# A change to a kernel

A Trainium2 kernel in raw Bass. Each change is traced through the code before it is run; then its result is given, and at the end why.

## The inputs

The reference program's inputs, by name, type and shape:

~~~text
x: float32 [4, 256, 128]
ctx_1024: float32 [4, 256, 128]
g_xattn: float32 [1]
g_ffn: float32 [1]
L0_ffn_router_w: float32 [8, 128]
L0_ffn_actor_w1: float32 [50, 128]
L0_ffn_actor_b1: float32 [50]
L0_ffn_actor_w2: float32 [6, 50]
L0_ffn_actor_b2: float32 [6]
L0_ffn_gate_w: float32 [8, 336, 128]
L0_ffn_up_w: float32 [8, 336, 128]
L0_ffn_down_w: float32 [8, 128, 336]
~~~

## The kernel

This version passes the check below. Parts that the changes do not touch are left out, as marked.

~~~python
from contextlib import ExitStack
import concourse.bass as bass
from concourse import mybir
BATCH, ROWS, DIM = 4, 256, 128
EXPERTS, INNER, MAX_K, ACTOR = 8, 336, 6, 50
P = 128
TILES = BATCH * ROWS // P
HALVES = ROWS // P
DIRS = 2
PROBLEMS = DIRS * BATCH
LANE_COLS = 32
LANES = ROWS // LANE_COLS
QUAD = 32
QUADS = P // QUAD
PAIR = PROBLEMS // QUADS
LAG = 2
GROUP = 8
RING = 4 * GROUP
SKEW = LAG * (LANES - 1)
STEPS = P + SKEW
GROUPS = -(-STEPS // GROUP)
FIRST_TURN = 7
BLOCK = 8
BLOCKS = P // BLOCK
CHUNK_ENDS = [64, 112, 128]
CHUNKS = len(CHUNK_ENDS)
SLOT = QUAD // PAIR
D_PROBLEM = ROWS * P
D_SIZE = PROBLEMS * D_PROBLEM
M_PAD = 16
M_ROW = 2 * (M_PAD + P + 16)
M_LANE = LANE_COLS * M_ROW - 2 * LAG
M_PROBLEM = LANES * M_LANE
M_SIZE = PROBLEMS * M_PROBLEM + 2 * M_ROW
SUB = 112
SUBS = INNER // SUB
HALF_TOKENS = BATCH * P
FAR = 1e30
LABEL = 1.0 / 1024
ACTOR_PAD = 64
TURN_BANK = [7, 3]
MAP_BANKS = 6
DOWN_LAG = 3
POOL_LOWS = 8
SCALE_FIRST = (0, HALVES * EXPERTS - 2)
UNITS = HALVES * EXPERTS
V_TOTAL = UNITS * SUBS
V_SCORES = 7
def v_wide(u):
    return max(SUBS * u + DOWN_LAG + 1, V_SCORES + 1 + u)
def v_scale(u):
    if u == UNITS - 2:
        return V_TOTAL - 1
    return max(SUBS * u + DOWN_LAG + 3, V_SCORES + 2 + u)
def v_part(h):
    return v_scale((h + 1) * EXPERTS - 2) + (2 if h == HALVES - 1 else 3)
def v_turn(h):
    return v_scale((h + 1) * EXPERTS - 1) + (0 if h == HALVES - 1 else 2)
def adds(u):
    return u - u // EXPERTS - (u + 1) // EXPERTS
C_IDENT, C_DIAG, C_BATCH, C_EARLIER, C_ORDER, C_FIRST, C_MINE, C_PICK, C_LANE = 0, 128, 144, 272, 336, 344, 345, 349, 357
C_TURN = C_LANE + 12 * LANES
C_WIDTH = C_TURN + P
H_IDENT, H_LABEL, H_TWICE, H_TWICE2, H_TWICE4 = 0, 128, 384, 640, 896
H_WIDTH = 1152
def build(nc, x_tok, ctx_t, ctx_blk, gates, w_gate, w_up, w_down, w_router, w_a1, b_a1, w_a2, b_a2,
          const32, const16, const_meet, dist_dram, mask_dram, out):
    F32, F16, F32R = mybir.dt.float32, mybir.dt.float16, mybir.dt.float32r
    ALU, ACT, AX = mybir.AluOpType, mybir.ActivationFunctionType, mybir.AxisListType
    with ExitStack() as stack:
        def sb(name, shape, dtype=F32):
            return stack.enter_context(nc.sbuf_tensor(name, shape, dtype))
        def sem(name):
            return stack.enter_context(nc.semaphore(name))
        x = sb("x", [P, TILES, DIM])
        c32 = sb("c32", [P, C_WIDTH])
        c16 = sb("c16", [P, H_WIDTH], F16)
# ... lines 78 to 92 left out
        with nc.sbuf_tensor("gu_w", [P, EXPERTS, 2, INNER], F32) as gu_w, \
                nc.sbuf_tensor("dn_w", [SUB, EXPERTS, SUBS * DIM], F32) as dn_w:
# ... lines 95 to 103 left out
        alignment = ExitStack()
        def sb(name, shape, dtype=F32):
            return alignment.enter_context(nc.sbuf_tensor(name, shape, dtype))
        KT = sb("KT", [P, HALVES, PROBLEMS, P, 2], F16)
        ctxb = sb("ctxb", [P, BLOCK, DIM])
        ctx_part = sb("ctx_part", [P, BLOCK, DIM], F32R)
        ctx_hi = sb("ctx_hi", [P, BLOCK, BATCH, DIM], F32R)
        ctx_lo = sb("ctx_lo", [P, BLOCK, BATCH, DIM], F32R)
        early = ExitStack()
        def sb(name, shape, dtype=F32):
            return early.enter_context(nc.sbuf_tensor(name, shape, dtype))
        ctxT = sb("ctxT", [P, BATCH * ROWS])
        ctxsq = sb("ctxsq", [P, BATCH * ROWS])
        xnT = sb("xnT", [P, DIRS, TILES * P])
        DT = sb("DT", [P, HALVES * DIRS, BATCH, P])
        Dk = sb("Dk", [P, LANE_COLS, STEPS])
        ring = sb("ring", [P, RING, LANE_COLS + 1])
        mring = sb("mring", [P, RING, LANE_COLS])
        minus = sb("minus", [P, P])
        K = sb("K", [P, LANE_COLS, STEPS + 2, 2], F16)
        cheapest = sb("cheapest", [PROBLEMS, 1])
        top_place = sb("top_place", [PROBLEMS, 1])
        early.close()
        def sb(name, shape, dtype=F32):
            return alignment.enter_context(nc.sbuf_tensor(name, shape, dtype))
        notleft = sb("notleft", [P, BLOCK, ROWS], F16)
        up = sb("up", [P, BLOCK, ROWS], F16)
        exit2 = sb("exit2", [P, BLOCK, ROWS], F16)
        upsum = sb("upsum", [P, BLOCK, ROWS], F16)
        lab = sb("lab", [P, 2, ROWS + 1], F16)
        lab_t = sb("lab_t", [P, ROWS], F16)
        lab_e = sb("lab_e", [P, ROWS], F16)
# ... lines 136 to 143 left out
        def sb(name, shape, dtype=F32):
            return stack.enter_context(nc.sbuf_tensor(name, shape, dtype))
# ... lines 146 to 170 left out
        bank = [stack.enter_context(nc.psum_tensor(f"bank{i}", [P, 512], F32)) for i in range(8)]
        x_in, ctx_in, c32_in, c16_in, ctxb_in = map(sem, ("x_in", "ctx_in", "c32_in", "c16_in", "ctxb_in"))
        gates_in, weights_in, router_in = map(sem, ("gates_in", "weights_in", "router_in"))
        cleared = sem("cleared")
        ring_clear = sem("ring_clear")
        dve_step = sem("dve_step")
# ... lines 177 to 182 left out
        dot_psum, sqdist_ready, dist_ready = map(sem, ("dot_psum", "sqdist_ready", "dist_ready"))
        dist_stored = [sem(f"dist_stored_{h}") for h in range(HALVES)]
        lane_in = [sem(f"lane_in_{lane}") for lane in range(LANES)]
        turned_ready = sem("turned_ready")
        bb_psum, table_in, ends_psum, met, traced_ready = map(sem, ("bb_psum", "table_in", "ends_psum", "met", "traced_ready"))
        masks_stored = sem("masks_stored")
        sweep = sem("sweep")
        diff_ready = sem("diff_ready")
        signs_ready = sem("signs_ready")
        masks_moved = sem("masks_moved")
        w_hi_ready, w_lo_ready = sem("w_hi_ready"), sem("w_lo_ready")
        masks_psum, notleft_ready, up_ready, exit_ready = map(sem, ("masks_psum", "notleft_ready", "up_ready", "exit_ready"))
        up_label_ready, upsum_ready = sem("up_label_ready"), sem("upsum_ready")
        labels_ready, map_psum, entries_ready = map(sem, ("labels_ready", "map_psum", "entries_ready"))
# ... lines 197 to 212 left out
        stack.enter_context(nc.allow_non_contiguous_dma(reason="single columns of small operands"))
        block = stack.enter_context(nc.Block())
        ident = c32[:, C_IDENT:C_IDENT + P]
        ident16 = c16[:, H_IDENT:H_IDENT + P]
        def half16(t, at):
            return t[:, at:at + ROWS]
        def map_at(i):
            return bank[i // 2 % MAP_BANKS][0:PROBLEMS, (i % 2) * ROWS:(i % 2 + 1) * ROWS]
        units = [(h, e) for h in range(HALVES) for e in range(EXPERTS)]
        def low_operands(v):
            slot = v % (2 * SUBS)
            return dict(out=act_lo[:, slot, :], in0=act[:, v % 2, :], in1=act_hi[:, slot, :].bitcast(F32), op=ALU.subtract)
        def low_made(v):
            return (pool_low_ready, v + 1) if v < POOL_LOWS else (act_lo_ready, v + 1 - POOL_LOWS)
        def dist_at(g, c, i):
            return g * D_PROBLEM + c * P + i
        def dist_store(part):
            h, direction = part // DIRS, part % DIRS
            dst = bass.AP(dist_dram.tensor, dist_at(direction * BATCH, h * P, 0), [[P, P], [D_PROBLEM, BATCH], [1, P]])
            return dst, DT[:, part, :, :]
        def lanes_load(lane):
            src = bass.AP(dist_dram.tensor, dist_at(0, lane * LANE_COLS, 0), [[D_PROBLEM, PROBLEMS], [P, LANE_COLS], [1, P]])
            return Dk[lane:P:SLOT, :, LAG * lane:LAG * lane + P], src
        def group_len(group):
            return min(GROUP, STEPS - group * GROUP)
        def chunk_steps(chunk):
            groups_to = [0] + [-(-(end + SKEW) // GROUP) for end in CHUNK_ENDS]
            sent, upto = [0 if not g else min(g * GROUP, STEPS) + 1 for g in groups_to[chunk:chunk + 2]]
            return sent, upto, groups_to[chunk + 1]
        def mask_at(g, c, row):
            return g * M_PROBLEM + c * M_ROW + 2 * (M_PAD + row)
        def mask_store(chunk, g):
            sent, upto, _ = chunk_steps(chunk)
            dst = bass.AP(mask_dram.tensor, mask_at(g, 0, sent - 1),
                          [[M_LANE, LANES], [M_ROW, LANE_COLS], [1, 2 * (upto - sent)]])
            return dst, K[g * SLOT:g * SLOT + LANES, :, sent:upto, :].rearrange("c j t m -> c j (t m)")
        def mask_load(chunk, h):
            begin, end = ([0] + CHUNK_ENDS)[chunk:chunk + 2]
            src = bass.AP(mask_dram.tensor, mask_at(0, h * P, begin),
                          [[M_ROW, P], [M_PROBLEM, PROBLEMS], [1, 2 * (end - begin)]])
            return KT[:, h, :, begin:end, :].rearrange("p g t m -> p g (t m)"), src
        meeting = slice(0, PROBLEMS)
        place, place_label = xnT[meeting, 0, 0:2 * ROWS], xnT[meeting, 0, 2 * ROWS:4 * ROWS]
        is_best, total = ctxsq[meeting, 0:2 * ROWS], ctxsq[meeting, 2 * ROWS:4 * ROWS]
        ranked, ends = xnT[meeting, 1, 0:2 * ROWS], xnT[meeting, 1, 2 * ROWS:3 * ROWS]
        def last_row(lane):
            return (P - 1 + LAG * lane) % RING
        @block.sync
        def _(sp):
            sp.dma_start(x[:], x_tok).then_inc(x_in, 16)
            sp.dma_start(c32[:], const32).then_inc(c32_in, 16)
            sp.dma_start(gin[:], gates).then_inc(gates_in, 16)
# ... lines 265 to 273 left out
            for lane in range(LANES):
                sp.wait_ge(lane_in[lane], 16)
            sp.dma_start(c16[:], const16).then_inc(c16_in, 16)
            sp.dma_start(ctxb[:], ctx_blk).then_inc(ctxb_in, 16)
            sp.dma_start(gu_w[:, :, 0, :], w_gate).then_inc(weights_in, 16)
            sp.dma_start(gu_w[:, :, 1, :], w_up).then_inc(weights_in, 16)
            sp.dma_start(dn_w[:], w_down).then_inc(weights_in, 16)
            for dst, src in ((wr[:], w_router), (wa1[:], w_a1), (ba1[:], b_a1), (wa2[0:ACTOR, :], w_a2),
                             (wa2[ACTOR:ACTOR + 1, :], b_a2)):
                sp.dma_start(dst, src).then_inc(router_in, 16)
            for chunk in range(CHUNKS):
                groups = chunk_steps(chunk)[2]
                sp.wait_ge(signs_ready, 2 * groups)
                for g in range(PROBLEMS):
                    sp.dma_start(*mask_store(chunk, g)).then_inc(masks_stored, 16)
                sp.wait_ge(masks_stored, 16 * PROBLEMS * (chunk + 1))
                for h in range(HALVES):
                    sp.dma_start(*mask_load(chunk, h)).then_inc(masks_moved, 16)
            for h in range(HALVES):
                sp.wait_ge(result_ready, h + 1)
                sp.dma_start(out[:, h], result[:, h * BATCH:(h + 1) * BATCH, :]).then_inc(out_done, 16)
            sp.wait_ge(out_done, 16 * HALVES)
        @block.gpsimd
        def _(pool):
            nc.gpsimd.memset(warm_in[:], 0.0).then_inc(warm_clear, 1)
            nc.gpsimd.memset(warm_w[:], 0.0).then_inc(warm_clear, 1)
            nc.gpsimd.memset(ones[:], 1.0).then_inc(cleared, 1)
            nc.gpsimd.memset(Dk[:], FAR).then_inc(cleared, 1)
            nc.gpsimd.memset(K[:, :, 0:2, :], 0.0).then_inc(cleared, 1)
            pool.wait_ge(ctx_hi_ready, 1)
            nc.gpsimd.tensor_tensor(out=ctxb[:], in0=ctxb[:], in1=ctx_part[:].bitcast(F32), op=ALU.subtract)\
                .then_inc(ctx_low, 1)
            for k in range(EXPERTS):
                pool.wait_ge(w_hi_ready, 2 * (k + 1))
                nc.gpsimd.tensor_tensor(out=gu_lo[:, k], in0=gu_w[:, k], in1=gu_hi[:, k].bitcast(F32), op=ALU.subtract)\
                    .then_inc(w_lo_ready, 1)
                nc.gpsimd.tensor_tensor(out=dn_lo[:, k], in0=dn_w[:, k], in1=dn_hi[:, k].bitcast(F32), op=ALU.subtract)\
                    .then_inc(w_lo_ready, 1)
            pool.wait_ge(up_label_ready, 1)
            pool.wait_ge(c16_in, 16)
            pool.wait_ge(labels_ready, 1)
            nc.gpsimd.tensor_tensor(out=upsum[:], in0=upsum[:],
                                    in1=half16(c16, H_TWICE2).unsqueeze(1).to_broadcast([P, BLOCK, ROWS]),
                                    op=ALU.add).then_inc(upsum_ready, 1)
            pool.wait_ge(upsum_ready, 1)
            pool.wait_ge(notleft_ready, BLOCK // 2)
            nc.gpsimd.tensor_tensor(out=exit2[:], in0=upsum[:], in1=notleft[:], op=ALU.mult).then_inc(exit_ready, 1)
            pool.wait_ge(x1_ready, HALVES)
            nc.gpsimd.memset(actor[32:ACTOR_PAD, :], 1.0).then_inc(actor_ones, 1)
            def add_expert(u):
                h, e = units[u]
                if 0 < e < EXPERTS - 1:
                    pool.wait_ge(pool_low_ready, min(v_scale(u) + 2, POOL_LOWS))
                    pool.wait_ge(scaled_ready, u + 1)
                    if e > 1:
                        pool.wait_ge(acc_ready, adds(u) - 1)
                    nc.gpsimd.tensor_tensor(out=acc[:, h], in0=acc[:, h], in1=scaled[:, u % 2], op=ALU.add)\
                        .then_inc(acc_ready, 1)
# ... lines 332 to 349 left out
        def _(sc):
# ... lines 351 to 360 left out
            for h in range(HALVES):
                sc.wait_ge(xnT_psum, BATCH * (h + 1))
                if h:
                    sc.wait_ge(turned_ready, 1)
                nc.scalar.activation(xnT[:, 0, h * 512:(h + 1) * 512], bank[h][:], ACT.Copy, scale=-2.0).then_inc(xnT_ready, 1)
            for part in range(HALVES * DIRS):
                sc.wait_ge(sqdist_ready, BATCH * (part + 1))
                nc.scalar.activation(DT[:, part], DT[:, part], ACT.Sqrt).then_inc(dist_ready, 1)
            def sign_group(group):
                n, t = group_len(group), group * GROUP
                sc.wait_ge(diff_ready, 2 * (group + 1))
                for plane in range(2):
                    nc.scalar.activation(K[:, :, t + 1 + plane:t + 1 + plane + n, plane], bank[group % 4][:, plane * ROWS:plane * ROWS + n * LANE_COLS].rearrange("p (t j) -> p j t", t=n),
                                         ACT.Sign).then_inc(signs_ready, 1)
            def expert_highs(k):
                sc.wait_ge(weights_in, 48)
                nc.scalar.activation(gu_hi[:, k], gu_w[:, k], ACT.Copy).then_inc(w_hi_ready, 1)
                nc.scalar.activation(dn_hi[:, k], dn_w[:, k], ACT.Copy).then_inc(w_hi_ready, 1)
            nc.scalar.activation(minus[:], ident, ACT.Copy, scale=-1.0).then_inc(minus_ready, 1)
            sc.wait_ge(cleared, 3)
            for group in range(FIRST_TURN):
                sign_group(group)
# ... lines 383 to 400 left out
            for b in range(BATCH):
                nc.scalar.activation(ctx_lo[:, :, b, :], ctxb[:], ACT.Copy,
                                     scale=c32[:, C_MINE + b:C_MINE + b + 1]).then_inc(ctx_lo_ready, 1)
            for pr in range(BLOCK // 2):
                sc.wait_ge(masks_psum, 2 * (pr + 1))
                src = bank[4 + pr][:].bitcast(F16)[:, 0:2 * ROWS].rearrange("p (r j) -> p r j", r=2)
                nc.scalar.activation(up[:, 2 * pr:2 * pr + 2, :], src, ACT.Relu).then_inc(up_ready, 1)
            sc.wait_ge(up_ready, BLOCK // 2)
            nc.scalar.activation(upsum[:], up[:], ACT.Copy, scale=LABEL).then_inc(up_label_ready, 1)
            for r in range(BLOCK - 1, -1, -1):
                sc.wait_ge(traced_ready, BLOCK - r)
                nc.scalar.activation(path[0:P // 2, r, :], traced[0:P // 2, r, :], ACT.Copy).then_inc(path_ready, 1)
                nc.scalar.activation(path[P // 2:P, r, :], traced[P // 2:P, r, ::-1], ACT.Copy).then_inc(path_ready, 1)
            def roots(h):
                tiles = slice(h * BATCH, (h + 1) * BATCH)
                sc.wait_ge(var2_ready, h + 1)
                nc.scalar.activation(std[:, tiles], var[:, tiles], ACT.Sqrt).then_inc(std2_ready, 1)
            def high_tokens(h):
                sc.wait_ge(xT_psum, h + 1)
                nc.scalar.activation(xT_hi[:, h * 512:(h + 1) * 512], bank[6 + h][:], ACT.Copy).then_inc(xT_hi_ready, 1)
            def whole_tokens(h):
                sc.wait_ge(xT_lo_ready, h + 1)
                nc.scalar.activation(xT[:, h * 512:(h + 1) * 512], bank[6 + h][:], ACT.Copy).then_inc(xT_ready, 1)
# ... lines 424 to 430 left out
            def silu_tile(v):
                sc.wait_ge(gu_psum, v + 1)
                if v >= 2:
                    sc.wait_ge(act_ready, v - 1)
                nc.scalar.activation(silu[:, v % 2, :], bank[v % 2][0:SUB, :], ACT.Silu).then_inc(silu_ready, 1)
            def high_part(v):
                sc.wait_ge(act_ready, v + 1)
                if v >= 2 * SUBS:
                    sc.wait_ge(down_psum, v - 2 * SUBS + 1)
                nc.scalar.activation(act_hi[:, v % (2 * SUBS), :], act[:, v % 2, :], ACT.Copy).then_inc(act_hi_ready, 1)
# ... lines 441 to 466 left out
        def _(dve):
            steps = [0]
            def link(ins):
                steps[0] += 1
                ins.then_inc(dve_step, 1)
                dve.wait_ge(dve_step, steps[0])
            def moments(src, tiles, var_sem):
                for n in tiles:
                    nc.vector.bn_stats(stats[:, n, :], src[:, n, :]).then_inc(dve_step, 1)
                steps[0] += len(tiles)
                dve.wait_ge(dve_step, steps[0])
                for n in tiles:
                    nc.vector.bn_aggr(mv[:, n, :], stats[:, n, :]).then_inc(dve_step, 1)
                steps[0] += len(tiles)
                dve.wait_ge(dve_step, steps[0])
                own = slice(tiles[0], tiles[-1] + 1)
                nc.vector.tensor_scalar(var[:, own], mv[:, own, 1], 1e-5, None, ALU.add).then_inc(var_sem, 1)
            def normed(src, tiles, out_sem):
                own = slice(tiles[0], tiles[-1] + 1)
                link(nc.vector.reciprocal(rstd[:, own], std[:, own]))
                if out_sem is xn_ready:
                    link(nc.vector.tensor_tensor(out=square[:], in0=rstd[:], in1=rstd[:], op=ALU.mult))
                    nc.vector.scalar_tensor_tensor(out=bb[:], in0=mv[:, :, 1], scalar=float(DIM), in1=square[:],
                                                   op0=ALU.mult, op1=ALU.mult).then_inc(bb_ready, 1)
                for n in tiles:
                    nc.vector.tensor_scalar(xn[:, n, :], src[:, n, :], mv[:, n, 0:1], rstd[:, n:n + 1],
                                            ALU.subtract, ALU.mult).then_inc(out_sem, 1)
# ... lines 494 to 552 left out
            nc.vector.scalar_tensor_tensor(out=ranked, in0=place, scalar=top_place[:, 0:1],
                                           in1=place_label, op0=ALU.is_equal, op1=ALU.mult,
                                           accum_out=entry[:, BLOCKS - 1:BLOCKS]).then_inc(met, 1)
            dve.wait_ge(met, 1)
            dve.wait_ge(w_lo_ready, 2 * EXPERTS)
            link(nc.vector.memset(lab[:, :, 0:1], 0.0))
            dve.wait_ge(c16_in, 16)
            link(nc.vector.tensor_copy(lab[:, 0, 1:ROWS + 1], half16(c16, H_LABEL)))
            def not_left(pr):
                dve.wait_ge(masks_psum, 2 * (pr + 1))
                src = bank[pr][:].bitcast(F16)[:, 0:2 * ROWS].rearrange("p (r j) -> p r j", r=2)
                nc.vector.tensor_scalar(notleft[:, 2 * pr:2 * pr + 2, :], src, 0.0, None, ALU.is_ge)\
                    .then_inc(notleft_ready, 1)
            not_left(0)
            for r in range(BLOCK):
                src, dst = lab[:, r % 2], lab[:, (r + 1) % 2]
                dve.wait_ge(up_ready, r // 2 + 1)
                nc.vector.tensor_tensor(out=lab_t[:], in0=src[:, 1:ROWS + 1], in1=up[:, r, :], op=ALU.min)\
                  .then_inc(dve_step, 1)
                if r % 2 and r < BLOCK - 1:
                    not_left(r // 2 + 1)
                steps[0] += 1
                dve.wait_ge(dve_step, steps[0])
                link(nc.vector.tensor_tensor(out=lab_e[:], in0=lab_t[:], in1=src[:, 0:ROWS], op=ALU.max))
                dve.wait_ge(notleft_ready, r // 2 + 1)
                scan = nc.vector.tensor_tensor_scan(out=dst[:, 1:ROWS + 1], data0=notleft[:, r, :], data1=lab_e[:],
                                                    initial=0.0, op0=ALU.max, op1=ALU.min)
                if r < BLOCK - 1:
                    link(scan)
                else:
                    scan.then_inc(labels_ready, 1)
            for k in range(BLOCKS - 1, 0, -1):
                i = BLOCKS - 1 - k
                dve.wait_ge(map_psum, min(i // 2 * 2 + 2, BLOCKS - 1))
                if k < BLOCKS - 1:
                    dve.wait_ge(entries_ready, BLOCKS - 1 - k)
# ... lines 589 to 597 left out
            def path_row(r):
                nc.vector.scalar_tensor_tensor(out=traced[:, r, :], in0=half16(c16, H_TWICE4), scalar=q[:, r:r + 1],
                                               in1=within[:, r, :], op0=ALU.is_gt, op1=ALU.mult).then_inc(traced_ready, 1)
# ... lines 601 to 611 left out
            def residual(h):
                tiles = slice(h * BATCH, (h + 1) * BATCH)
                dve.wait_ge(attn_psum, h + 1)
                nc.vector.scalar_tensor_tensor(out=x1[:, tiles, :], in0=bank[h][:].rearrange("p (b d) -> p b d", b=BATCH),
                                               scalar=tg[:, 0:1], in1=x[:, tiles, :], op0=ALU.mult, op1=ALU.add)\
                    .then_inc(x1_ready, 1)
            def low_tokens(h):
                dve.wait_ge(xT_hi_ready, h + 1)
                nc.vector.tensor_tensor(out=xT_lo[:, h * 512:(h + 1) * 512], in0=bank[6 + h][:],
                                        in1=xT_hi[:, h * 512:(h + 1) * 512].bitcast(F32), op=ALU.subtract)\
                    .then_inc(xT_lo_ready, 1)
# ... lines 623 to 635 left out
            def wide(a, n):
                return a.unsqueeze(2).to_broadcast([P, TILES, n])
            top, total_prob, inv, best, where, spare = tile1
            def largest():
                dve.wait_ge(router_psum, 1)
                link(nc.vector.tensor_copy(logit[:], bank[6][:, 0:64].rearrange("p (n e) -> p n e", n=TILES)))
                link(nc.vector.tensor_reduce(out=top[:], in_=logit[:], axis=AX.X, op=ALU.max))
                nc.vector.tensor_tensor(out=shifted[:], in0=logit[:], in1=wide(top[:], EXPERTS), op=ALU.subtract)\
                    .then_inc(shifted_ready, 1)
            def rank_equal():
                mine = logit[:].unsqueeze(3).to_broadcast([P, TILES, EXPERTS, EXPERTS])
                others = logit[:].unsqueeze(2).to_broadcast([P, TILES, EXPERTS, EXPERTS])
                earlier = c32[:, C_EARLIER:C_EARLIER + 64].rearrange("p (e o) -> p e o", e=EXPERTS)
                link(nc.vector.tensor_tensor(out=pair[:], in0=others, in1=mine, op=ALU.is_equal))
                link(nc.vector.tensor_tensor(out=pair[:], in0=pair[:],
                                             in1=earlier.unsqueeze(1).to_broadcast([P, TILES, EXPERTS, EXPERTS]),
                                             op=ALU.mult))
            def rank_larger():
                mine = logit[:].unsqueeze(3).to_broadcast([P, TILES, EXPERTS, EXPERTS])
                others = logit[:].unsqueeze(2).to_broadcast([P, TILES, EXPERTS, EXPERTS])
                link(nc.vector.tensor_tensor(out=pair2[:], in0=others, in1=mine, op=ALU.is_gt))
                link(nc.vector.tensor_tensor(out=pair[:], in0=pair[:], in1=pair2[:], op=ALU.add))
                link(nc.vector.tensor_reduce(out=rank[:], in_=pair[:], axis=AX.X, op=ALU.add))
            def counts():
                dve.wait_ge(choice_psum, 1)
                link(nc.vector.tensor_scalar(choice[:], bank[7][:, 0:64].rearrange("p (n e) -> p n e", n=TILES)[:, :, 0:MAX_K],
                                             -30.0, 30.0, ALU.max, ALU.min))
                link(nc.vector.tensor_reduce(out=best[:], in_=choice[:], axis=AX.X, op=ALU.max))
                link(nc.vector.tensor_tensor(out=first[:], in0=choice[:], in1=wide(best[:], MAX_K), op=ALU.is_equal))
                order = c32[:, C_ORDER:C_ORDER + MAX_K].unsqueeze(1).to_broadcast([P, TILES, MAX_K])
                link(nc.vector.tensor_tensor(out=first[:], in0=first[:], in1=order, op=ALU.mult))
                link(nc.vector.tensor_reduce(out=where[:], in_=first[:], axis=AX.X, op=ALU.max))
                link(nc.vector.tensor_tensor(out=rank[:], in0=rank[:], in1=wide(where[:], EXPERTS), op=ALU.add))
                link(nc.vector.tensor_scalar(rank[:], rank[:], MAX_K + 1.0, tg[:, 1:2], ALU.is_lt, ALU.mult))
            def scores():
                dve.wait_ge(exp_ready, 1)
                link(nc.vector.tensor_reduce(out=total_prob[:], in_=prob[:], axis=AX.X, op=ALU.add))
                link(nc.vector.reciprocal(inv[:], total_prob[:]))
                link(nc.vector.tensor_tensor(out=prob[:], in0=prob[:], in1=wide(inv[:], EXPERTS), op=ALU.mult))
                link(nc.vector.tensor_tensor(out=prob[:], in0=prob[:], in1=rank[:], op=ALU.mult))
                link(nc.vector.tensor_copy(score_r[:], prob[:]))
                link(nc.vector.tensor_copy(score2[:, :, 0:EXPERTS], score_r[:].bitcast(F32)))
                nc.vector.tensor_tensor(out=score2[:, :, EXPERTS:2 * EXPERTS], in0=prob[:], in1=score_r[:].bitcast(F32),
                                        op=ALU.subtract).then_inc(score_ready, 1)
            def product(v):
                dve.wait_ge(silu_ready, v + 1)
                if v >= 2:
                    dve.wait_ge(act_hi_ready, v - 1)
                    dve.wait_ge(*low_made(v - 2))
                nc.vector.tensor_tensor(out=act[:, v % 2, :], in0=silu[:, v % 2, :], in1=bank[2 + v % 2][0:SUB, :],
                                        op=ALU.mult).then_inc(act_ready, 1)
            def low_part(v):
                dve.wait_ge(act_ready, v + 1)
                dve.wait_ge(act_hi_ready, v + 1)
                dve.wait_ge(down_psum, v - 2 * SUBS + 1)
                nc.vector.tensor_tensor(**low_operands(v)).then_inc(act_lo_ready, 1)
# ... lines 692 to 702 left out
            def finish(h, last):
                tiles = slice(h * BATCH, (h + 1) * BATCH)
                if last:
                    dve.wait_ge(last_psum, h + 1)
                    dve.wait_ge(partial_ready, h + 1)
                else:
                    dve.wait_ge(acc_psum, h + 1)
                nc.vector.tensor_tensor(out=result[:, tiles, :], in0=bank[TURN_BANK[h] if last else 7][:].rearrange("p (b d) -> p b d", b=BATCH),
                                        in1=(result if last else x1)[:, tiles, :], op=ALU.add)\
                    .then_inc(result_ready if last else partial_ready, 1)
# ... lines 713 to 739 left out
        def _(pe):
            mm = nc.tensor.matmul
            def warm_up(count, at=0):
                for _ in range(count):
                    last = mm(bank[at][:], warm_w[:], warm_in[:], start=True, stop=True)
                last.then_inc(warm, 1)
# ... lines 746 to 769 left out
            def group_diffs(group):
                s, n = group * GROUP % RING, group_len(group)
                pe.wait_ge(sweep, 3 * (group * GROUP + n))
                if group >= 4:
                    pe.wait_ge(signs_ready, 2 * (group - 3))
                left = ring[:, s:s + n, 0:LANE_COLS]
                for plane, other in enumerate((mring[:, s:s + n, :], ring[:, s:s + n, 1:LANE_COLS + 1])):
                    dst = bank[group % 4][:, plane * ROWS:plane * ROWS + n * LANE_COLS]
                    mm(dst, ident, left, start=True, stop=False)
                    mm(dst, minus[:], other, start=False, stop=True).then_inc(diff_ready, 1)
# ... lines 780 to 785 left out
            for part in range(2):
                for lane in range(LANES):
# ... lines 788 to 790 left out
                    mm(bank[5][0:PROBLEMS, at:at + LANE_COLS], picked, row[:, LANE_COLS:0:-1] if part else row[:, 1:LANE_COLS + 1],
                       start=True, stop=True).then_inc(ends_psum, 1)
            pe.wait_ge(warm, 1)
            pe.wait_ge(signs_ready, 2 * GROUPS)
            warm_up(16)
            pe.wait_ge(met, 1)
            pe.wait_ge(c16_in, 16)
            pe.wait_ge(masks_moved, 16 * HALVES * CHUNKS)
            pe.wait_ge(sqdist_ready, DIRS * TILES)
            for r in range(BLOCK):
                for plane in range(2):
                    for h in range(HALVES):
                        at = (r % 2) * ROWS + h * P
                        src = KT[:, h].rearrange("p g (k r) m -> p (g k) r m", r=BLOCK)[:, :, r, plane]
                        last = nc.tensor.transpose(bank[plane * 4 + r // 2][:].bitcast(F16)[:, at:at + P], src, ident16)
                last.then_inc(masks_psum, 1)
            pe.wait_ge(labels_ready, 1)
            pe.wait_ge(up_ready, BLOCK // 2)
            for k in range(BLOCKS - 1, 0, -1):
                i = BLOCKS - 1 - k
                if i % 2 == 0 and i >= 2 * MAP_BANKS:
                    pe.wait_ge(entries_ready, i - 2 * MAP_BANKS + 2)
                mm(map_at(i), ident16[:, k::BLOCKS], lab[:, 0, 1:ROWS + 1], start=True, stop=True).then_inc(map_psum, 1)
            pe.wait_ge(entries_ready, BLOCKS - 9)
            warm_up(8, 7)
            pe.wait_ge(entries_ready, BLOCKS - 1)
            pe.wait_ge(gate_ready, 1)
            mm(bank[6][:, 0:BLOCKS], c32[0:PROBLEMS, C_BATCH:C_BATCH + P], entry[:], start=True, stop=True)\
                .then_inc(entry_psum, 1)
            warm_up(9, 7)
            pe.wait_ge(ctx_hi_ready, 1 + BATCH)
            pe.wait_ge(ctx_lo_ready, BATCH)
            pe.wait_ge(up_ready, BLOCK // 2)
            pe.wait_ge(notleft_ready, BLOCK // 2)
            for i, r in enumerate(range(BLOCK - 1, -1, -1)):
                pe.wait_ge(path_ready, 2 * (i + 1))
                for h in range(HALVES):
# ... lines 828 to 830 left out
                    if i == BLOCK - 1:
                        last.then_inc(attn_psum, 1)
            warm_up(14, 7)
            def turn_tokens(h):
                for b in range(BATCH):
                    pe.wait_ge(xn2_ready, h * BATCH + b + 1)
                    last = nc.tensor.transpose(bank[6 + h][:, b * P:(b + 1) * P], xn[:, h * BATCH + b, :], ident)
                last.then_inc(xT_psum, 1)
            turn_tokens(0)
            warm_up(8, 7)
            def split_mm(dst, w_hi, w_lo, a_hi, a_lo, start, stop):
                mm(dst, w_hi, a_hi, start=start, stop=False)
                mm(dst, w_hi, a_lo, start=False, stop=False)
                return mm(dst, w_lo, a_hi, start=False, stop=stop)
# ... lines 845 to 858 left out
            def down(v):
                u, m = v // SUBS, v % SUBS
                h, e = units[u]
                pe.wait_ge(act_hi_ready, v + 1)
                pe.wait_ge(*low_made(v))
                if m == 0 and u >= 2:
                    pe.wait_ge(scaled_ready, u - 1)
                slot, col = v % (2 * SUBS), slice(m * DIM, (m + 1) * DIM)
                split_mm(bank[4 + u % 2][:], dn_hi[:, e, col], dn_lo[:, e, col], act_hi[:, slot, :], act_lo[:, slot, :],
                         m == 0, m == SUBS - 1).then_inc(down_psum, 1)
            def router_actor():
                pe.wait_ge(router_in, 80)
                for h in range(HALVES):
                    pe.wait_ge(xT_ready, h + 1)
                    mm(bank[4 + h][0:ACTOR, :], wa1[:], xT[:, h * 512:(h + 1) * 512], start=True, stop=True)\
                        .then_inc(actor_psum, 1)
                    for n in range(h * BATCH, (h + 1) * BATCH):
                        last = mm(bank[6][:, n * EXPERTS:(n + 1) * EXPERTS], xT[:, n * P:(n + 1) * P], wr[:],
                                  start=True, stop=True)
                last.then_inc(router_psum, 1)
            def choices():
                pe.wait_ge(actor_ready, HALVES)
                for n in range(TILES):
                    dst = bank[7][:, n * EXPERTS:n * EXPERTS + MAX_K]
                    last = mm(dst, actor[0:ACTOR + 1, n * P:(n + 1) * P], wa2[:], start=True, stop=True)
                last.then_inc(choice_psum, 1)
            pe.wait_ge(w_lo_ready, 2 * EXPERTS)
            for v in range(v_turn(HALVES - 1) + 1):
# ... lines 887 to 915 left out
                for h in range(HALVES):
# ... lines 917 to 923 left out
                    if v == v_turn(h):
# ... lines 925 to 930 left out
                        for b in range(BATCH):
                            last = nc.tensor.transpose(bank[TURN_BANK[h]][:, b * P:(b + 1) * P], scaled[:, u % 2, b * P:(b + 1) * P], ident)
                        last.then_inc(last_psum, 1)
def constants():
    import numpy as np
    c32 = np.zeros((P, C_WIDTH), np.float32)
    p = np.arange(P)
    c32[p, C_IDENT + p] = 1
    c32[p, C_DIAG + p % BLOCKS] = 1
    c32[p // BLOCKS, C_BATCH + p] = 1
    e = np.arange(EXPERTS)
    c32[:, C_EARLIER:C_EARLIER + 64] = (e[None, :] < e[:, None]).reshape(-1)
    c32[p, C_TURN + P - 1 - p] = 1
    for lane in range(LANES):
        for x in range(12):
            g = x % PROBLEMS
            c32[g * SLOT + lane, C_LANE + 12 * lane + x] = 1
    c32[:, C_ORDER:C_ORDER + MAX_K] = MAX_K - np.arange(MAX_K)
    c32[p, C_MINE + p // BLOCKS % BATCH] = 1
    c32[p, C_PICK + p % EXPERTS] = 1
    c32[:, C_FIRST] = np.where(p % SLOT == 0, 0.0, FAR)
    c16 = np.zeros((P, H_WIDTH), np.float16)
    c16[p, H_IDENT + p] = 1
    j = np.arange(ROWS)
    for at, v in ((H_LABEL, 2 * j + 1), (H_TWICE, 2 * j), (H_TWICE2, 2 * j + 2), (H_TWICE4, 2 * j + 4)):
        c16[:, at:at + ROWS] = v * LABEL
    meet = np.zeros((PROBLEMS, 2, 2, ROWS), np.float32)
    for g in range(PROBLEMS):
# ... lines 959 to 964 left out
def kernel(x, ctx_1024, g_xattn, g_ffn, L0_ffn_router_w, L0_ffn_actor_w1, L0_ffn_actor_b1, L0_ffn_actor_w2,
# ... lines 966 to 970 left out
    c32, c16, meet = constants()
    ctx = a(ctx_1024).reshape(BATCH, DIRS, P, DIM)
    ctx = np.stack([ctx[:, 0], ctx[:, 1, ::-1]], axis=1)
    arrays = {
        "x_tok": a(x).reshape(BATCH, HALVES, P, DIM).transpose(2, 1, 0, 3).reshape(P, TILES, DIM),
        "ctx_t": ctx.transpose(1, 0, 2, 3).reshape(PROBLEMS * P, DIM).T,
        "ctx_blk": ctx.transpose(1, 0, 2, 3).reshape(PROBLEMS * BLOCKS, BLOCK, DIM),
        "gates": np.concatenate([a(g_xattn), a(g_ffn)]).reshape(1, 2),
        "w_gate": a(L0_ffn_gate_w).transpose(2, 0, 1),
        "w_up": a(L0_ffn_up_w).transpose(2, 0, 1),
# ... lines 981 to 992 left out
    aps = [nc.dram_tensor(k, v.shape, mybir.dt.from_np(v.dtype), kind="ExternalInput").ap() for k, v in arrays.items()]
    out = nc.dram_tensor("out", (P, HALVES, BATCH, DIM), mybir.dt.float32, kind="ExternalOutput").ap()
    dist_dram = nc.dram_tensor("dist_dram", (D_SIZE,), mybir.dt.float32, kind="Internal").ap()
    mask_dram = nc.dram_tensor("mask_dram", (M_SIZE,), mybir.dt.float16, kind="Internal").ap()
# ... lines 997 to 1001 left out
~~~

## The check

Each version is built for the chip and then run in the instruction-level simulator with its race detector on. The run must end, and the outputs must be finite and agree with the reference within bounds. A version can fail by a data race, a semaphore race, a deadlock, NaN or inf, wrong values, a read of memory that it has not written, or a refusal by the build. The simulator fills memory that was never written with NaN and refuses most reads of bytes that still belong to an earlier tile.

## Change 1, to the kernel above

~~~diff
--- before.py
+++ after.py
@@ -22,21 +22,21 @@
 FIRST_TURN = 7
 BLOCK = 8
 BLOCKS = P // BLOCK
-CHUNK_ENDS = [64, 112, 128]
+CHUNK_ENDS = [48, 96, 120, 128]
 CHUNKS = len(CHUNK_ENDS)
 SLOT = QUAD // PAIR
 D_PROBLEM = ROWS * P
 D_SIZE = PROBLEMS * D_PROBLEM
-M_PAD = 16
-M_ROW = 2 * (M_PAD + P + 16)
-M_LANE = LANE_COLS * M_ROW - 2 * LAG
-M_PROBLEM = LANES * M_LANE
-M_SIZE = PROBLEMS * M_PROBLEM + 2 * M_ROW
+M_ROW = 2 * ROWS
+M_PROBLEM = P * M_ROW
+M_SIZE = PROBLEMS * M_PROBLEM
+HALF_PARTS = P // DIRS
 SUB = 112
 SUBS = INNER // SUB
 HALF_TOKENS = BATCH * P
 FAR = 1e30
 LABEL = 1.0 / 1024
+TIE = 1e-30
 ACTOR_PAD = 64
 TURN_BANK = [7, 3]
 MAP_BANKS = 6
@@ -60,9 +60,10 @@
     return u - u // EXPERTS - (u + 1) // EXPERTS
 C_IDENT, C_DIAG, C_BATCH, C_EARLIER, C_ORDER, C_FIRST, C_MINE, C_PICK, C_LANE = 0, 128, 144, 272, 336, 344, 345, 349, 357
 C_TURN = C_LANE + 12 * LANES
-C_WIDTH = C_TURN + P
-H_IDENT, H_LABEL, H_TWICE, H_TWICE2, H_TWICE4 = 0, 128, 384, 640, 896
-H_WIDTH = 1152
+C_TIE = C_TURN + P
+C_WIDTH = C_TIE + 2
+H_BLOCK, H_LABEL, H_TWICE, H_TWICE2, H_TWICE4, H_EXIT = 0, 128, 384, 640, 896, 1152
+H_WIDTH = 1408
 def build(nc, x_tok, ctx_t, ctx_blk, gates, w_gate, w_up, w_down, w_router, w_a1, b_a1, w_a2, b_a2,
           const32, const16, const_meet, dist_dram, mask_dram, out):
     F32, F16, F32R = mybir.dt.float32, mybir.dt.float16, mybir.dt.float32r
@@ -104,7 +105,7 @@
         alignment = ExitStack()
         def sb(name, shape, dtype=F32):
             return alignment.enter_context(nc.sbuf_tensor(name, shape, dtype))
-        KT = sb("KT", [P, HALVES, PROBLEMS, P, 2], F16)
+        masks = sb("masks", [P, BLOCK, ROWS, 2], F16)
         ctxb = sb("ctxb", [P, BLOCK, DIM])
         ctx_part = sb("ctx_part", [P, BLOCK, DIM], F32R)
         ctx_hi = sb("ctx_hi", [P, BLOCK, BATCH, DIM], F32R)
@@ -120,14 +121,12 @@
         ring = sb("ring", [P, RING, LANE_COLS + 1])
         mring = sb("mring", [P, RING, LANE_COLS])
         minus = sb("minus", [P, P])
-        K = sb("K", [P, LANE_COLS, STEPS + 2, 2], F16)
+        K = sb("K", [P, STEPS + 2, LANE_COLS, 2], F16)
         cheapest = sb("cheapest", [PROBLEMS, 1])
         top_place = sb("top_place", [PROBLEMS, 1])
         early.close()
         def sb(name, shape, dtype=F32):
             return alignment.enter_context(nc.sbuf_tensor(name, shape, dtype))
-        notleft = sb("notleft", [P, BLOCK, ROWS], F16)
-        up = sb("up", [P, BLOCK, ROWS], F16)
         exit2 = sb("exit2", [P, BLOCK, ROWS], F16)
         upsum = sb("upsum", [P, BLOCK, ROWS], F16)
         lab = sb("lab", [P, 2, ROWS + 1], F16)
@@ -185,7 +184,7 @@
         lane_in = [sem(f"lane_in_{lane}") for lane in range(LANES)]
         turned_ready = sem("turned_ready")
         bb_psum, table_in, ends_psum, met, traced_ready = map(sem, ("bb_psum", "table_in", "ends_psum", "met", "traced_ready"))
-        masks_stored = sem("masks_stored")
+        masks_stored = [sem(f"masks_stored_{chunk}") for chunk in range(CHUNKS)]
         sweep = sem("sweep")
         diff_ready = sem("diff_ready")
         signs_ready = sem("signs_ready")
@@ -213,7 +212,6 @@
         stack.enter_context(nc.allow_non_contiguous_dma(reason="single columns of small operands"))
         block = stack.enter_context(nc.Block())
         ident = c32[:, C_IDENT:C_IDENT + P]
-        ident16 = c16[:, H_IDENT:H_IDENT + P]
         def half16(t, at):
             return t[:, at:at + ROWS]
         def map_at(i):
@@ -235,22 +233,21 @@
             return Dk[lane:P:SLOT, :, LAG * lane:LAG * lane + P], src
         def group_len(group):
             return min(GROUP, STEPS - group * GROUP)
-        def chunk_steps(chunk):
-            groups_to = [0] + [-(-(end + SKEW) // GROUP) for end in CHUNK_ENDS]
-            sent, upto = [0 if not g else min(g * GROUP, STEPS) + 1 for g in groups_to[chunk:chunk + 2]]
-            return sent, upto, groups_to[chunk + 1]
-        def mask_at(g, c, row):
-            return g * M_PROBLEM + c * M_ROW + 2 * (M_PAD + row)
-        def mask_store(chunk, g):
-            sent, upto, _ = chunk_steps(chunk)
-            dst = bass.AP(mask_dram.tensor, mask_at(g, 0, sent - 1),
-                          [[M_LANE, LANES], [M_ROW, LANE_COLS], [1, 2 * (upto - sent)]])
-            return dst, K[g * SLOT:g * SLOT + LANES, :, sent:upto, :].rearrange("c j t m -> c j (t m)")
-        def mask_load(chunk, h):
-            begin, end = ([0] + CHUNK_ENDS)[chunk:chunk + 2]
-            src = bass.AP(mask_dram.tensor, mask_at(0, h * P, begin),
-                          [[M_ROW, P], [M_PROBLEM, PROBLEMS], [1, 2 * (end - begin)]])
-            return KT[:, h, :, begin:end, :].rearrange("p g t m -> p g (t m)"), src
+        def chunk_rows(chunk):
+            return ([0] + CHUNK_ENDS)[chunk], CHUNK_ENDS[chunk]
+        def groups_for(chunk, lane):
+            return -(-(CHUNK_ENDS[chunk] + LAG * lane) // GROUP)
+        def mask_store(chunk, lane):
+            begin, end = chunk_rows(chunk)
+            dst = bass.AP(mask_dram.tensor, begin * M_ROW + 2 * LANE_COLS * lane,
+                          [[M_PROBLEM, PROBLEMS], [M_ROW, end - begin], [1, 2 * LANE_COLS]])
+            own = slice(begin + LAG * lane + 1, end + LAG * lane + 1)
+            return dst, K[lane:P:SLOT, own, :, :].rearrange("g t j m -> g t (j m)")
+        def mask_load(block, direction):
+            at = direction * HALF_PARTS + block * BATCH
+            src = bass.AP(mask_dram.tensor, direction * BATCH * M_PROBLEM + block * BLOCK * M_ROW,
+                          [[M_PROBLEM, BATCH], [1, BLOCK * M_ROW]])
+            return masks[at:at + BATCH].rearrange("p r j m -> p (r j m)"), src
         meeting = slice(0, PROBLEMS)
         place, place_label = xnT[meeting, 0, 0:2 * ROWS], xnT[meeting, 0, 2 * ROWS:4 * ROWS]
         is_best, total = ctxsq[meeting, 0:2 * ROWS], ctxsq[meeting, 2 * ROWS:4 * ROWS]
@@ -281,14 +278,18 @@
             for dst, src in ((wr[:], w_router), (wa1[:], w_a1), (ba1[:], b_a1), (wa2[0:ACTOR, :], w_a2),
                              (wa2[ACTOR:ACTOR + 1, :], b_a2)):
                 sp.dma_start(dst, src).then_inc(router_in, 16)
-            for chunk in range(CHUNKS):
-                groups = chunk_steps(chunk)[2]
-                sp.wait_ge(signs_ready, 2 * groups)
-                for g in range(PROBLEMS):
-                    sp.dma_start(*mask_store(chunk, g)).then_inc(masks_stored, 16)
-                sp.wait_ge(masks_stored, 16 * PROBLEMS * (chunk + 1))
-                for h in range(HALVES):
-                    sp.dma_start(*mask_load(chunk, h)).then_inc(masks_moved, 16)
+            for group in range(1, GROUPS + 2):
+                for chunk in range(CHUNKS):
+                    for lane in range(LANES):
+                        if groups_for(chunk, lane) == group:
+                            sp.wait_ge(signs_ready, 2 * group)
+                            sp.dma_start(*mask_store(chunk, lane)).then_inc(masks_stored[chunk], 16)
+                    if groups_for(chunk, LANES - 1) + (chunk < CHUNKS - 1) == group:
+                        begin, end = chunk_rows(chunk)
+                        sp.wait_ge(masks_stored[chunk], 16 * LANES)
+                        for block in range(begin // BLOCK, end // BLOCK):
+                            for direction in range(DIRS):
+                                sp.dma_start(*mask_load(block, direction)).then_inc(masks_moved, 16)
             for h in range(HALVES):
                 sp.wait_ge(result_ready, h + 1)
                 sp.dma_start(out[:, h], result[:, h * BATCH:(h + 1) * BATCH, :]).then_inc(out_done, 16)
@@ -299,7 +300,8 @@
             nc.gpsimd.memset(warm_w[:], 0.0).then_inc(warm_clear, 1)
             nc.gpsimd.memset(ones[:], 1.0).then_inc(cleared, 1)
             nc.gpsimd.memset(Dk[:], FAR).then_inc(cleared, 1)
-            nc.gpsimd.memset(K[:, :, 0:2, :], 0.0).then_inc(cleared, 1)
+            nc.gpsimd.memset(K[:, 0:2, :, :], 0.0).then_inc(cleared, 1)
+            pool.wait_ge(met, 1)
             pool.wait_ge(ctx_hi_ready, 1)
             nc.gpsimd.tensor_tensor(out=ctxb[:], in0=ctxb[:], in1=ctx_part[:].bitcast(F32), op=ALU.subtract)\
                 .then_inc(ctx_low, 1)
@@ -313,11 +315,11 @@
             pool.wait_ge(c16_in, 16)
             pool.wait_ge(labels_ready, 1)
             nc.gpsimd.tensor_tensor(out=upsum[:], in0=upsum[:],
-                                    in1=half16(c16, H_TWICE2).unsqueeze(1).to_broadcast([P, BLOCK, ROWS]),
+                                    in1=half16(c16, H_EXIT).unsqueeze(1).to_broadcast([P, BLOCK, ROWS]),
                                     op=ALU.add).then_inc(upsum_ready, 1)
             pool.wait_ge(upsum_ready, 1)
-            pool.wait_ge(notleft_ready, BLOCK // 2)
-            nc.gpsimd.tensor_tensor(out=exit2[:], in0=upsum[:], in1=notleft[:], op=ALU.mult).then_inc(exit_ready, 1)
+            pool.wait_ge(masks_moved, 16 * DIRS * BLOCKS)
+            nc.gpsimd.tensor_tensor(out=exit2[:], in0=upsum[:], in1=masks[:, :, :, 0], op=ALU.mult).then_inc(exit_ready, 1)
             pool.wait_ge(x1_ready, HALVES)
             nc.gpsimd.memset(actor[32:ACTOR_PAD, :], 1.0).then_inc(actor_ones, 1)
             def add_expert(u):
@@ -370,8 +372,9 @@
                 n, t = group_len(group), group * GROUP
                 sc.wait_ge(diff_ready, 2 * (group + 1))
                 for plane in range(2):
-                    nc.scalar.activation(K[:, :, t + 1 + plane:t + 1 + plane + n, plane], bank[group % 4][:, plane * ROWS:plane * ROWS + n * LANE_COLS].rearrange("p (t j) -> p j t", t=n),
-                                         ACT.Sign).then_inc(signs_ready, 1)
+                    nc.scalar.activation(K[:, t + 1 + plane:t + 1 + plane + n, :, plane],
+                                         bank[group % 4][:, plane * ROWS:plane * ROWS + n * LANE_COLS].rearrange("p (t j) -> p t j", t=n),
+                                         ACT.Sign, bias=c32[:, C_TIE + plane:C_TIE + plane + 1]).then_inc(signs_ready, 1)
             def expert_highs(k):
                 sc.wait_ge(weights_in, 48)
                 nc.scalar.activation(gu_hi[:, k], gu_w[:, k], ACT.Copy).then_inc(w_hi_ready, 1)
@@ -401,12 +404,9 @@
             for b in range(BATCH):
                 nc.scalar.activation(ctx_lo[:, :, b, :], ctxb[:], ACT.Copy,
                                      scale=c32[:, C_MINE + b:C_MINE + b + 1]).then_inc(ctx_lo_ready, 1)
-            for pr in range(BLOCK // 2):
-                sc.wait_ge(masks_psum, 2 * (pr + 1))
-                src = bank[4 + pr][:].bitcast(F16)[:, 0:2 * ROWS].rearrange("p (r j) -> p r j", r=2)
-                nc.scalar.activation(up[:, 2 * pr:2 * pr + 2, :], src, ACT.Relu).then_inc(up_ready, 1)
-            sc.wait_ge(up_ready, BLOCK // 2)
-            nc.scalar.activation(upsum[:], up[:], ACT.Copy, scale=LABEL).then_inc(up_label_ready, 1)
+            sc.wait_ge(met, 1)
+            sc.wait_ge(masks_moved, 16 * DIRS * BLOCKS)
+            nc.scalar.activation(upsum[:], masks[:, :, :, 1], ACT.Copy, scale=0.5 * LABEL).then_inc(up_label_ready, 1)
             for r in range(BLOCK - 1, -1, -1):
                 sc.wait_ge(traced_ready, BLOCK - r)
                 nc.scalar.activation(path[0:P // 2, r, :], traced[0:P // 2, r, :], ACT.Copy).then_inc(path_ready, 1)
@@ -554,28 +554,15 @@
                                            in1=place_label, op0=ALU.is_equal, op1=ALU.mult,
                                            accum_out=entry[:, BLOCKS - 1:BLOCKS]).then_inc(met, 1)
             dve.wait_ge(met, 1)
-            dve.wait_ge(w_lo_ready, 2 * EXPERTS)
             link(nc.vector.memset(lab[:, :, 0:1], 0.0))
             dve.wait_ge(c16_in, 16)
             link(nc.vector.tensor_copy(lab[:, 0, 1:ROWS + 1], half16(c16, H_LABEL)))
-            def not_left(pr):
-                dve.wait_ge(masks_psum, 2 * (pr + 1))
-                src = bank[pr][:].bitcast(F16)[:, 0:2 * ROWS].rearrange("p (r j) -> p r j", r=2)
-                nc.vector.tensor_scalar(notleft[:, 2 * pr:2 * pr + 2, :], src, 0.0, None, ALU.is_ge)\
-                    .then_inc(notleft_ready, 1)
-            not_left(0)
+            dve.wait_ge(masks_moved, 16 * DIRS * BLOCKS)
             for r in range(BLOCK):
                 src, dst = lab[:, r % 2], lab[:, (r + 1) % 2]
-                dve.wait_ge(up_ready, r // 2 + 1)
-                nc.vector.tensor_tensor(out=lab_t[:], in0=src[:, 1:ROWS + 1], in1=up[:, r, :], op=ALU.min)\
-                  .then_inc(dve_step, 1)
-                if r % 2 and r < BLOCK - 1:
-                    not_left(r // 2 + 1)
-                steps[0] += 1
-                dve.wait_ge(dve_step, steps[0])
+                link(nc.vector.tensor_tensor(out=lab_t[:], in0=src[:, 1:ROWS + 1], in1=masks[:, r, :, 1], op=ALU.min))
                 link(nc.vector.tensor_tensor(out=lab_e[:], in0=lab_t[:], in1=src[:, 0:ROWS], op=ALU.max))
-                dve.wait_ge(notleft_ready, r // 2 + 1)
-                scan = nc.vector.tensor_tensor_scan(out=dst[:, 1:ROWS + 1], data0=notleft[:, r, :], data1=lab_e[:],
+                scan = nc.vector.tensor_tensor_scan(out=dst[:, 1:ROWS + 1], data0=masks[:, r, :, 0], data1=lab_e[:],
                                                     initial=0.0, op0=ALU.max, op1=ALU.min)
                 if r < BLOCK - 1:
                     link(scan)
@@ -792,25 +779,15 @@
                        start=True, stop=True).then_inc(ends_psum, 1)
             pe.wait_ge(warm, 1)
             pe.wait_ge(signs_ready, 2 * GROUPS)
-            warm_up(16)
+            warm_up(4)
             pe.wait_ge(met, 1)
             pe.wait_ge(c16_in, 16)
-            pe.wait_ge(masks_moved, 16 * HALVES * CHUNKS)
-            pe.wait_ge(sqdist_ready, DIRS * TILES)
-            for r in range(BLOCK):
-                for plane in range(2):
-                    for h in range(HALVES):
-                        at = (r % 2) * ROWS + h * P
-                        src = KT[:, h].rearrange("p g (k r) m -> p (g k) r m", r=BLOCK)[:, :, r, plane]
-                        last = nc.tensor.transpose(bank[plane * 4 + r // 2][:].bitcast(F16)[:, at:at + P], src, ident16)
-                last.then_inc(masks_psum, 1)
             pe.wait_ge(labels_ready, 1)
-            pe.wait_ge(up_ready, BLOCK // 2)
             for k in range(BLOCKS - 1, 0, -1):
                 i = BLOCKS - 1 - k
                 if i % 2 == 0 and i >= 2 * MAP_BANKS:
                     pe.wait_ge(entries_ready, i - 2 * MAP_BANKS + 2)
-                mm(map_at(i), ident16[:, k::BLOCKS], lab[:, 0, 1:ROWS + 1], start=True, stop=True).then_inc(map_psum, 1)
+                mm(map_at(i), c16[:, H_BLOCK + k * PROBLEMS:H_BLOCK + (k + 1) * PROBLEMS], lab[:, 0, 1:ROWS + 1], start=True, stop=True).then_inc(map_psum, 1)
             pe.wait_ge(entries_ready, BLOCKS - 9)
             warm_up(8, 7)
             pe.wait_ge(entries_ready, BLOCKS - 1)
@@ -820,8 +797,6 @@
             warm_up(9, 7)
             pe.wait_ge(ctx_hi_ready, 1 + BATCH)
             pe.wait_ge(ctx_lo_ready, BATCH)
-            pe.wait_ge(up_ready, BLOCK // 2)
-            pe.wait_ge(notleft_ready, BLOCK // 2)
             for i, r in enumerate(range(BLOCK - 1, -1, -1)):
                 pe.wait_ge(path_ready, 2 * (i + 1))
                 for h in range(HALVES):
@@ -936,8 +911,10 @@
     c32 = np.zeros((P, C_WIDTH), np.float32)
     p = np.arange(P)
     c32[p, C_IDENT + p] = 1
-    c32[p, C_DIAG + p % BLOCKS] = 1
-    c32[p // BLOCKS, C_BATCH + p] = 1
+    problem, block = p // HALF_PARTS * BATCH + p % BATCH, p % HALF_PARTS // BATCH
+    c32[p, C_DIAG + block] = 1
+    c32[problem, C_BATCH + p] = 1
+    c32[:, C_TIE], c32[:, C_TIE + 1] = TIE, -TIE
     e = np.arange(EXPERTS)
     c32[:, C_EARLIER:C_EARLIER + 64] = (e[None, :] < e[:, None]).reshape(-1)
     c32[p, C_TURN + P - 1 - p] = 1
@@ -946,13 +923,14 @@
             g = x % PROBLEMS
             c32[g * SLOT + lane, C_LANE + 12 * lane + x] = 1
     c32[:, C_ORDER:C_ORDER + MAX_K] = MAX_K - np.arange(MAX_K)
-    c32[p, C_MINE + p // BLOCKS % BATCH] = 1
+    c32[p, C_MINE + p % BATCH] = 1
     c32[p, C_PICK + p % EXPERTS] = 1
     c32[:, C_FIRST] = np.where(p % SLOT == 0, 0.0, FAR)
     c16 = np.zeros((P, H_WIDTH), np.float16)
-    c16[p, H_IDENT + p] = 1
+    c16[p, H_BLOCK + block * PROBLEMS + problem] = 1
     j = np.arange(ROWS)
-    for at, v in ((H_LABEL, 2 * j + 1), (H_TWICE, 2 * j), (H_TWICE2, 2 * j + 2), (H_TWICE4, 2 * j + 4)):
+    for at, v in ((H_LABEL, 2 * j + 1), (H_TWICE, 2 * j), (H_TWICE2, 2 * j + 2), (H_TWICE4, 2 * j + 4),
+                  (H_EXIT, 2 * j + 2.5)):
         c16[:, at:at + ROWS] = v * LABEL
     meet = np.zeros((PROBLEMS, 2, 2, ROWS), np.float32)
     for g in range(PROBLEMS):
@@ -974,7 +952,7 @@
     arrays = {
         "x_tok": a(x).reshape(BATCH, HALVES, P, DIM).transpose(2, 1, 0, 3).reshape(P, TILES, DIM),
         "ctx_t": ctx.transpose(1, 0, 2, 3).reshape(PROBLEMS * P, DIM).T,
-        "ctx_blk": ctx.transpose(1, 0, 2, 3).reshape(PROBLEMS * BLOCKS, BLOCK, DIM),
+        "ctx_blk": ctx.reshape(BATCH, DIRS, BLOCKS, BLOCK, DIM).transpose(1, 2, 0, 3, 4).reshape(P, BLOCK, DIM),
         "gates": np.concatenate([a(g_xattn), a(g_ffn)]).reshape(1, 2),
         "w_gate": a(L0_ffn_gate_w).transpose(2, 0, 1),
         "w_up": a(L0_ffn_up_w).transpose(2, 0, 1),
~~~

### Trace

1. Hunks in the diff's order.
- Constants: `CHUNK_ENDS` has four chunks; the mask DRAM layout becomes `[problem][row][512]`; `TIE`, `C_TIE` and `H_EXIT` are new; `H_BLOCK` replaces `H_IDENT`.
- Allocation: `KT` becomes `masks`; `K` becomes step-major; `notleft` and `up` go.
- Semaphores: `masks_stored` becomes one per chunk; `ident16` goes.
- Helpers: `mask_store` goes by lane, `mask_load` by block and direction.
- SP: a new store/load schedule.
- Pool: a new `met` wait; `H_EXIT` and `masks` operands.
- ACT: `Sign` takes a bias; `upsum` is made from `masks`.
- DVE: the `w_lo_ready` wait and `not_left` go; the label loop reads `masks`.
- PE: the transposes and several waits go; the map weights change.
- Host: partition order of `C_DIAG`, `C_BATCH`, `C_MINE` and `ctx_blk`.

2. Sizes. `masks` takes 8·256·2·2 = 8192 B; `KT` took 2·8·128·2·2 = 8192 B. `K` takes 144·32·2·2 = 18432 B in both orders. `c16` grows 512 B and `c32` 8 B; the late set shrinks 8192 B. The full total cannot be formed from the printed lines.

3. Do the K indices match? SKEW = 14, STEPS = 142. Row i of a lane is step i + 2·lane. Plane 0 of step t lands at t+1, plane 1 at t+2, so row i sits at i + 2·lane + 1, and `own = slice(begin + LAG * lane + 1, ...)` starts there. Last: 128 + 14 + 1 = 143, inside 144. Plane 1 of row 0, lane 0 is index 1, cleared by `memset(K[:, 0:2, :, :], 0.0)`; for lane 1 it is index 3, written at t = 1. Every byte sent is written.

4. Does the store wait cover its rows? Chunk 0, lane 0: ceil(48/8) = 6 groups, steps 0..47. Chunk 0, lane 7: ceil(62/8) = 8. Chunk 3, lane 7: ceil(142/8) = 18 = GROUPS. Highest step needed is end−1+2·lane, inside the group count. Later groups write higher indices per plane, so no element is both stored and rewritten.

5. Are all loads issued? Chunk 0 loads at group 9, chunk 1 (110 → 14) at 15, chunk 2 (134 → 17) at 18, chunk 3 at 18 after its own stores, since the lane loop comes first. The range reaches 19. Blocks are 6+6+3+1 = 16, times two directions = 32 loads, 512 increments; waits ask `16 * DIRS * BLOCKS` = 512. Each chunk has 8 stores, 128, matching `16 * LANES`. Waiting for the full count with nothing else on that semaphore is what the Trainium skill's DMA engines page asks for; DRAM reads follow landed writes.

6. Addresses. The store has 8 partitions `lane:128:16`, i.e. problem g, and writes 64 elements at 64·lane of a 512-element row; eight lanes fill it. `mask_load(15, 1)` starts at partition 64+60 = 124, source problem 4, row 120, 4096 elements: it ends at M_SIZE = 524288 for problem 7. In bounds.

7. Partition order. Partition p holds problem p//64·4 + p%4, block p%64//4. `ctx_blk` transposed to (direction, block, batch) agrees, `C_MINE` uses p%4, and `H_BLOCK + k*8` gives an 8-column weight that selects block k. The reversed half `path[P // 2:P]` is still direction 1. The inner loop name `block` is local to the SP function, so the outer `block` is untouched.

8. Do ±1 masks alter the labels? Plane 0: a zero difference plus 1e-30 gives +1, as `is_ge` did. Left is now −1, but the scan's state starts at 0 and stays nonnegative, so max(−1, state) = max(0, state). Plane 1: zero minus 1e-30 gives −1; `min` gives −1, then `max` with a nonnegative left neighbour gives what 0 gave. Equal.

9. Exits. Old: 2j+2 plus 0 or 1. New: ±0.5 plus 2j+2.5, again 2j+2 or 2j+3. In fp16 512.5/1024 is a multiple of 2^-11, exact. Row 0 in lane 0 has mask 0, giving 2j+2.5 there; nothing is traced above row 0. `exit2` is negative where it used to be 0 for a left move. The consumer in lines 601 to 611 is left out; a comparison or maximum over positive labels does not notice, but that cannot be read.

10. Operand legality. The bias is `[P, 1]` fp32 in SBUF, ScalarE reads PSUM and writes SBUF. Masks at stride 2 in fp16 start at element-aligned addresses. Pool touches only SBUF. `minus` already needs `c32` before the first sign.

11. Reused bytes. Late tensors now run: `exit2` over `ctxT`, `upsum` over `ctxsq`, `lab` over `xnT`. `is_best` and `place` live there until `met`. DVE writes `lab` after `dve.wait_ge(met, 1)`; ACT gained `sc.wait_ge(met, 1)` before `upsum`; Pool writes `exit2` after its own `met` wait. Tensors reaching `K`, if any, come after `masks_moved`, hence after the stores.

12. The removed `w_lo_ready` wait: was it guarding bytes of `gu_w`? `ctxb` is loaded beside `gu_w` with nothing between, so the alignment stack cannot lie over `gu_w`; `lab` is inside that stack. Tensors of lines 95 to 103 are left out. Pool makes `exit_ready` after all its `w_lo` work, and tracing depends on `exit2`; PE still waits `w_lo_ready` before the experts.

13. The moved Pool work: can `met` depend on it? `met` needs the sweep, `ends_psum` and the table; the sweep's ring needs `group_diffs`, which needs signs from ACT. If ACT waited on `ctx_low` before the signs that `group_diffs` waits for, a cycle would close. Lines 383 to 400 are left out; the visible consumer, `ctx_lo`, comes after them, so nothing printed puts that wait before the last sign.

14. PE banks. Maps use banks 0..5, then 0 and 1 with `entries_ready` waits. Signs read banks 0..3; `signs_ready, 2 * GROUPS` stays. Bank 5 ends are consumed before `met`. Removed `sqdist_ready` is a DVE increment ahead of the sweep on DVE's in-order queue, and PE waits for `sweep` and `met`. The removed `up_ready` and `notleft_ready` guarded reads of transposes that no longer exist; the attention banks 0 and 1 follow `entries_ready, BLOCKS - 1`.

15. Weighing. No printed line yields a fault. The riskiest new access is `upsum` and `lab` over bytes of the meeting step, closed by the two `met` waits; the unresolved spots are the unseen `ctx_low` wait and the unseen `exit2` consumer. The forecast is a pass.

Verdict before the run: it passes the check (chance of passing: 78 in 100).

### Result

The version passed the check.

## Why change 1 passed

A near version failed with a data race:

~~~text
RaceCondition: Single-core race (core 0)
WRITE(upsum) without proper synchronization with prior op READ(ctxsq) which is DVE instruction #479, but this WRITE is only synchronized with DVE instructions through #473.
Prior Instruction I-1627 : DVE TensorScalarPtr wait:S[dve_step]>=23 out=[dt.float32@ctxsq_set:[[1024, 8], [1, 512]]] in=[dt.float32@ctxsq_set+512:[[1024, 8], [1, 512]], dt.float32@cheapest_set:[[1, 8], [1, 1]]] op0=AluOpType.is_equal reverse0=False op1=AluOpType.bypass reverse1=False apply_transpose=False is_tensor_scalar_addr=False is_scalar_tensor_tensor=False is_tensor_tensor_scan=False negate_second_output=False  update:S[dve_step]++1
[cut]
~~~

From that version to this one:

~~~diff
--- before.py
+++ after.py
@@ -302,5 +302,5 @@
             nc.gpsimd.memset(Dk[:], FAR).then_inc(cleared, 1)
             nc.gpsimd.memset(K[:, 0:2, :, :], 0.0).then_inc(cleared, 1)
-            pool.wait_ge(sweep, 3 * STEPS)
+            pool.wait_ge(met, 1)
             pool.wait_ge(ctx_hi_ready, 1)
             nc.gpsimd.tensor_tensor(out=ctxb[:], in0=ctxb[:], in1=ctx_part[:].bitcast(F32), op=ALU.subtract)\
@@ -405,4 +405,5 @@
                 nc.scalar.activation(ctx_lo[:, :, b, :], ctxb[:], ACT.Copy,
                                      scale=c32[:, C_MINE + b:C_MINE + b + 1]).then_inc(ctx_lo_ready, 1)
+            sc.wait_ge(met, 1)
             sc.wait_ge(masks_moved, 16 * DIRS * BLOCKS)
             nc.scalar.activation(upsum[:], masks[:, :, :, 1], ACT.Copy, scale=0.5 * LABEL).then_inc(up_label_ready, 1)
~~~

The riskiest place is the reuse of the meeting step's bytes. `early.close()` frees `ctxsq`, and by the printed sizes `upsum` (8·256·2 = 4096 B) takes exactly its place (1024·4 = 4096 B), since `exit2` fills that of `ctxT`. DVE still uses `is_best` and `total`, both views of `ctxsq`, in the meeting step, while ACT now makes `upsum` straight from `masks`.

The near version's run shows the fault: `WRITE(upsum)` was ordered only "through #473", while DVE instruction #479, I-1627, still read `ctxsq`. There ACT waited on `sc.wait_ge(masks_moved, 16 * DIRS * BLOCKS)`, which follows the signs and the DMAs but says nothing of the later DVE work.

The passing version adds `sc.wait_ge(met, 1)` before that activation. `met` is raised by the `ranked` instruction, the last printed one of the meeting step on DVE. The lines that hold I-1627 are left out, but both differing lines wait for `met`, and the pass under the race detector shows that this covers its read. The other differing line moves Pool's wait from `sweep` to `met`; if ACT waits for `ctx_low` in the left-out lines, that orders ACT too, so the run does not separate the two lines. Pool's own additions to `upsum` and its `exit2` write wait on `up_label_ready`, so they come behind the same wait. `lab` is written by DVE after `dve.wait_ge(met, 1)`.

The rule, that a write to reused bytes must be ordered after the earlier tensor's last reader, comes from the message; the overlap comes from the code.

On a chip. No chip run of this version is shown, and a pass in the simulator leaves that open.

The trace in hindsight. The forecast was right. Step 11 decided it: it placed `upsum` over `ctxsq` and named `sc.wait_ge(met, 1)`, the line that orders this write directly and that the near version lacked.



Step 9's `exit2` consumer, step 12's "tracing depends on `exit2`" and step 13's missing `ctx_low` cycle rested on left-out lines, as did step 11's "Tensors reaching `K`" and step 14's "`sqdist_ready` is a DVE increment". Step 12 also inferred the place of the whole alignment stack from `ctxb` alone. The pass settles, for the simulator, that no deadlock, race or wrong value follows from these; it does not show those reasons to be the right ones.

To carry over. When a change lets an engine write a late buffer sooner, find the earlier buffer in the same bytes and check that this engine waits, directly or through a chain, for that buffer's last use, read or write, not merely for its own input's arrival.
